# A change to a kernel

A Trainium2 kernel in Tile. Each change is traced through the code before it is run; then its result is given, and at the end why.

## The inputs

The reference program's inputs, by name, type and shape:

~~~text
x: float32 [2708, 256]
adj: float32 [2708, 2708]
L0_gnn_W: float32 [256, 256]
L0_gnn_B: float32 [256]
L0_ffn_Wg: float32 [256, 8]
L0_ffn_bg: float32 [8]
L0_ffn_W1: float32 [8, 256, 1024]
L0_ffn_b1: float32 [8, 1024]
L0_ffn_W2: float32 [8, 1024, 256]
L0_ffn_b2: float32 [8, 256]
L1_gnn_W: float32 [256, 256]
L1_gnn_b: float32 [256]
L1_ffn_W1: float32 [256, 1024]
L1_ffn_b1: float32 [1024]
L1_ffn_Wg: float32 [1024, 8]
L1_ffn_bg: float32 [8]
L1_ffn_Wd: float32 [8, 1024, 256]
L1_ffn_bd: float32 [8, 256]
L2_gnn_W: float32 [256, 256]
L2_gnn_attn_src: float32 [1, 256]
L2_gnn_attn_dst: float32 [1, 256]
L2_ffn_Wr: float32 [256, 8]
L2_ffn_br: float32 [8]
L2_ffn_W1: float32 [8, 256, 512]
L2_ffn_b1: float32 [8, 512]
L2_ffn_W2: float32 [8, 512, 256]
L2_ffn_b2: float32 [8, 256]
L2_ffn_gamma: float32 [256]
L2_ffn_beta: float32 [256]
L3_gnn_W: float32 [256, 256]
L3_gnn_a_l: float32 [4, 64]
L3_gnn_a_r: float32 [4, 64]
L3_ffn_weight: float32 [256, 256]
L3_ffn_bias: float32 [256]
~~~

## The kernel

This version passes the check below. Parts that the changes do not touch are left out, as marked.

~~~python
from contextlib import ExitStack
import concourse.bass as bass
import concourse.tile as tile
from concourse import mybir
from concourse.masks import make_identity
from concourse._compat import with_exitstack
F32 = mybir.dt.float32
U8 = mybir.dt.uint8
I32 = mybir.dt.int32
AF = mybir.ActivationFunctionType
ALU = mybir.AluOpType
AX = mybir.AxisListType
P = 128
N = 2708
D = 256
DC = D // P
E = 8
NT = (N + P - 1) // P
W = 512
Q = P // 4
FULL, LAST = N // P, N % P
SKIP = Q - LAST
assert 0 < LAST <= Q and FULL == NT - 1
GROUPS = [range(0, 9), range(9, 16), range(16, NT)]
# ... lines 25 to 34 left out
def load_tiles(nc, dst, tiles, src, first=0):
# ... lines 36 to 48 left out
def adj_ffn4(ctx: ExitStack, tc: tile.TileContext, a: dict, out: bass.AP):
    nc = tc.nc
    v, s, g, te = nc.vector, nc.scalar, nc.gpsimd, nc.tensor
# ... lines 52 to 55 left out
    def psum_pool(stack, tmp, acc):
        pools["psum"] = stack.enter_context(
            tc.tile_pool(name="psum", reuse_waits="tile", bufs=1, space=bass.MemoryType.PSUM))
# ... lines 59 to 117 left out
        for _ in range(3):
# ... lines 119 to 122 left out
    def stats(tiles, src=None, by_log=False):
        G = len(tiles)
# ... lines 125 to 147 left out
    def turn_to(xT, xn, r, bank=None):
# ... lines 149 to 153 left out
        for tiles in FOURS:
# ... lines 155 to 186 left out
    def times(xT, k, r, w_sb, n, bank=None):
# ... lines 188 to 218 left out
        for q, k, c0, w in parts:
            nc.sync.dma_start(dst[q * Q : q * Q + LAST, k : k + w],
                              a["adjT"][FULL * P :, c0 : c0 + w])
    def last_product(p, q, weights, k, values, stop=True):
        te.matmul(p, lhsT=weights[q * Q : q * Q + LAST, k : k + P],
                  rhs=values[q * Q : q * Q + LAST, : p.shape[1]], start=False, stop=stop,
                  tile_position=(q * Q, 0))
# ... lines 226 to 278 left out
    def route(pool, hot, G, first_row, last_rows, known):
# ... lines 280 to 290 left out
        te.matmul(q, lhsT=before, rhs=m, start=True, stop=False)
# ... lines 292 to 302 left out
        at = pool.tile([P, G, len(hot)], F32, name="r_at")
# ... lines 304 to 310 left out
    def blocks(pool, brief, known, NB, B, name, done=None, full=False, least=0):
# ... lines 312 to 317 left out
        for i, (start, held) in enumerate(known[:-1]):
# ... lines 319 to 343 left out
        v.tensor_tensor(hot, bi.to_broadcast([P, NB, E]),
                        end[:, None, :].to_broadcast([P, NB, E]), ALU.is_ge)
# ... lines 346 to 352 left out
        v.tensor_tensor(hot, eb.to_broadcast([P, NB, E]),
                        count[:, None, :E].to_broadcast([P, NB, E]), ALU.is_equal)
        part = brief.tile([P, NB, K, E], F32, name="b_part", tag="b_part" + name, bufs=1)
        v.tensor_tensor(part, hot[:, :, None, :].to_broadcast([P, NB, K, E]),
                        vec[:, None, :, :].to_broadcast([P, NB, K, E]), ALU.mult)
        of = pool.tile([P, NB, K, 1], F32, name="b_of", tag="b_of" + name)
        v.tensor_reduce(of, part, AX.X, ALU.add)
        of = of.rearrange("p b k o -> p b (k o)")
        pos = pool.tile([P, NB, M], F32, name="b_pos", tag="b_pos" + name)
        v.tensor_tensor(eb, bi, of[:, :, 0:1], ALU.add)
        v.scalar_tensor_tensor(pos, eb.to_broadcast([P, NB, M]), float(B),
                               lane[:, None, :M].to_broadcast([P, NB, M]), op0=ALU.mult, op1=ALU.add)
        row = pool.tile([P, NB, M], F32, name="b_row", tag="b_row" + name)
        step = pool.tile([P, NB, M], F32, name="b_step", tag="b_step" + name)
        ix = pool.tile([P, NB, M], I32, name="b_ix", tag="b_ix" + name)
        v.tensor_tensor(row, pos, of[:, :, 1:2].to_broadcast([P, NB, M]), ALU.add)
        for i in range(1, len(known) - 1):
            v.tensor_tensor(step, pos, of[:, :, 2 * i : 2 * i + 1].to_broadcast([P, NB, M]), ALU.is_ge)
            v.tensor_tensor(step, step, of[:, :, 2 * i + 1 : 2 * i + 2].to_broadcast([P, NB, M]),
# ... lines 372 to 378 left out
        v.tensor_tensor(step, pos, of[:, :, K - 1 : K].to_broadcast([P, NB, M]), ALU.is_ge)
        v.scalar_tensor_tensor(ix, step, 1e7, row, op0=ALU.mult, op1=ALU.add)
        return ei, ix, end[:, E - 1 :], nb[:, :, 0]
    scattered = {}
    def scatter(dst, ix, src, bound, group):
# ... lines 384 to 388 left out
        scattered.setdefault(group, []).append(i.ins)
# ... lines 390 to 402 left out
    def expert_of(item):
        return nc.values_load(item[0][0][0:1, item[1] : item[1] + 1], engines=[mybir.EngineType.SP],
                              min_val=0, max_val=E - 1,
                              skip_runtime_bounds_check_because="at most E - 1 by a minimum")
    class Blocks:
        def __init__(self, pool, given, weights):
            self.pool, self.given = pool, given
            self.weights, self.ahead, self.rows, self.at = weights, [], [], [0, 0]
            self.late = None
            self.ik, self.ok = "taken0", "given0"
        def fetch(self, item):
            self.ahead.append(self.weights(self.at[0], expert_of(item)))
            self.at[0] += 1
        def fetch_rows(self, item):
            (_, ix, *_), b, past, src, full = item
            pool, bufs = (self.pool, 2) if self.at[1] % 5 < 2 else (self.late, 3)
            self.at[1] += 1
# ... lines 420 to 422 left out
            for k in range(ix.shape[2]):
                gather(xs[:, k, :], src, ix[:, b, k : k + 1], src.shape[0] - 1, self.ik, past)
            self.rows.append((xs, ix.shape[2]))
        def turn(self, pool, rows, after=None):
            xs, n = rows
            xT = pool.tile([P, DC, 2 * P], F32, name="xTs", bufs=2)
            p = pools["psum"].tile([P, W], F32, name="turned", bufs=1)
            for k in range(n):
                for c in range(DC):
                    i = te.transpose(p[:, (c * 2 + k) * P : (c * 2 + k + 1) * P],
# ... lines 433 to 439 left out
        def run(self, pool, items, during=None, after=None):
# ... lines 441 to 448 left out
            for n in range(len(items)):
# ... lines 450 to 458 left out
                for f in range(HC):
                    if f % 2 == 0:
                        p = ps_acc().rearrange("p (k t) -> p k t", k=2)
                    for c in range(DC):
                        te.matmul(p[:, f % 2, : m * P], lhsT=w1[:, c, f * P : (f + 1) * P],
# ... lines 464 to 470 left out
                for k in range(m):
                    for f in range(HC):
                        te.matmul(q[:, k, :], lhsT=hT[:, f, k * P : (k + 1) * P], rhs=w2[:, f, :],
# ... lines 474 to 476 left out
                    scatter(self.given, xs[:, k, D : D + 1].bitcast(I32), y[:, k, :],
                            self.given.shape[0] - 1, self.ok)
# ... lines 479 to 482 left out
    class Units(Blocks):
        def __init__(self, pool, given, weights, hidden):
# ... lines 485 to 488 left out
            self.hs = [pool.tile([P, HC * P], F32, name="hs", tag="hs", bufs=3) for _ in range(3)]
# ... lines 490 to 492 left out
        def fetch_names(self, item):
            (_, ix, *_), b, past, src, full = item
            m = self.names[:, self.places[0], :]
            self.places[0] += 1
            i = gather(m, src, ix[:, b, :], src.shape[0] - 1, self.ik, past)
            if self.got is not None:
                after(i, self.got)
            self.named.append((m, src.shape[0]))
        def fetch_rows(self):
# ... lines 502 to 508 left out
            self.rows.append((m, h))
        def turn(self, pool, h):
            hT = pool.tile([P, HC, P], F32, name="hTs", bufs=3)
            for f in range(0, HC, 4):
                p = ps_acc()
                for i in range(4):
                    te.transpose(p[:, i * P : (i + 1) * P], h[:, (f + i) * P : (f + i + 1) * P], ident)
                s.copy(hT[:, f : f + 4, :], p.rearrange("p (f t) -> p f t", f=4))
# ... lines 517 to 522 left out
        def more(self, weights=True):
# ... lines 524 to 530 left out
        def run(self, pool, items, during=None):
# ... lines 532 to 537 left out
            while self.rows:
                w2, hT = self.ahead.pop(0), turned
                m, _ = self.rows.pop(0)
# ... lines 541 to 547 left out
                q = pools["psum"].tile([P, W], F32, name="yacc", bufs=2)[:, :D]
                for f in range(HC):
                    te.matmul(q, lhsT=hT[:, f, :], rhs=w2[:, f, :], start=(f == 0), stop=(f == HC - 1))
                v.tensor_tensor(y, q, w2[:, HC, :], ALU.add)
                v.tensor_scalar(y, y, m[:, 1:2], None, op0=ALU.mult)
                scatter(self.given, m[:, 0:1].bitcast(I32), y, self.given.shape[0] - 1, self.ok)
# ... lines 554 to 561 left out
    def blocks_left(used, most):
        return nc.values_load(used[0:1, :], engines=mybir.ALL_ENGINES, min_val=0, max_val=most,
                              skip_runtime_bounds_check_because="a sum of block numbers")
# ... lines 565 to 577 left out
    before = const.tile([P, P], F32, name="before")
    v.memset(before, 1.0)
    g.affine_select(before, before, pattern=[[1, P]], compare_op=ALU.is_gt, fill=0.0, base=0,
                    channel_multiplier=-1)
# ... lines 582 to 594 left out
    held = sum(rows(t) for q in GROUPS[:-1] for t in q)
    NA, MOST = 9, (2 * N + E * (P - 1)) // (2 * P)
    assert NA <= -(-(2 * held - E * (2 * P - 1)) // (2 * P))
    ALWAYS, HALVES = 13, 2
    with ExitStack() as l0:
        hw = l0.enter_context(tc.tile_pool(name="h0", side="right", reuse_waits="tile", bufs=1))
# ... lines 601 to 612 left out
        gate, gnn, sums = ExitStack(), ExitStack(), ExitStack()
        tp = gate.enter_context(tc.tile_pool(name="t0", reuse_waits="tile", bufs=2))
        gp = gnn.enter_context(tc.tile_pool(name="g0", reuse_waits="tile", bufs=3))
        w_sb = gp.tile([P, DC, D], F32, name="L0_gnn_W", bufs=1)
        first = nc.sync.dma_start(w_sb, a["L0_gnn_W"].rearrange("(c p) n -> p c n", p=P))
# ... lines 618 to 625 left out
        def send(tiles):
            G = len(tiles)
# ... lines 628 to 637 left out
            for i, t in enumerate(tiles):
# ... lines 639 to 644 left out
                for c in range(DC):
                    made = te.matmul(p[:r, :E], lhsT=xT[:, c, :r], rhs=wg[:, c, :],
                                   start=(c == 0), stop=(c == DC - 1))
                gated.append(made.ins.name)
# ... lines 649 to 654 left out
            for i, t in enumerate(tiles):
# ... lines 656 to 659 left out
        gsum = sums.enter_context(
            tc.tile_pool(name="gsum", reuse_waits="tile", bufs=1, space=bass.MemoryType.PSUM))
        centre(w_sb)
        def front(t0):
# ... lines 664 to 670 left out
            for i, t in enumerate(tiles):
# ... lines 672 to 682 left out
        for tiles in GROUPS:
            end = tiles is GROUPS[-1]
            own = [(t, (t - tiles[0]) * P, P) for t in tiles if t < FULL]
            c0, w = tiles[0] * P, own[-1][1] + P
            pairs = banks(tiles)
            acc = [gsum.tile([P, 2, D], F32, name="acc2", bufs=(GMAX + 1) // 2) for _ in pairs]
            places = {n: (n // 2 % 4, n // 8 * 2 + n % 2) for n in range(len(own))}
            begin = tiles is GROUPS[0]
            for j in range(FULL):
                r = rows(j)
                ad = gp.tile([P, GMAX * P], F32, name="adrow", bufs=5)[:r, :w]
                i = nc.sync.dma_start(ad, a["adjT"][j * P : j * P + r, c0 : c0 + w])
                after(i, reads[-1] if reads else first.ins.name)
                reads.append(i.ins.name)
# ... lines 697 to 703 left out
                if j == (FULL - 2 if begin else 12):
                    cols = [gp.tile([P, GMAX * P], F32, name=name, tag=name, bufs=bufs)[
                        :, : (1 + max(k for _, k in places.values())) * P]
                            for name, bufs in (("adrow", 5), ("y", 3), ("wt", 4))]
                    last_rows(cols[0], [(places[n][0], places[n][1] * P, c0 + n * P,
                                         min(2, len(own) - n) * P) for n in range(0, len(own), 2)], g)
                    weigh(*cols, P)
                    for n, t, _ in by_turns(own):
# ... lines 712 to 716 left out
                for p, pair in zip(acc, pairs):
                    for n in pair:
                        if n == len(own):
                            continue
                        _, k, q = own[n]
                        te.matmul(p[:q, n - pair[0], :], lhsT=wt[:, k : k + q],
                                  rhs=msg[:r, j, :], start=(j == 0 and n == pair[0]),
                                  stop=(j == FULL - 1 and n == pair[-1]))
                if end and j == 2:
# ... lines 726 to 732 left out
                    v.tensor_tensor(x[:LAST, FULL, :], x[:LAST, FULL, :], last, ALU.add)
                if end and j == NT - 5:
                    past = list(scattered["taken0"])
                    items = [(full, b, past, taken[0][: 2 * held], True) for b in range(NA)]
# ... lines 737 to 740 left out
            for p, pair in zip(acc, pairs):
                if pair[0] == len(own):
                    continue
                t, m, q = own[pair[0]][0], len(pair), own[pair[-1]][2]
                v.tensor_tensor(x[:q, t : t + m, :], x[:q, t : t + m, :], p[:q, :m, :], ALU.add)
            if end:
# ... lines 747 to 749 left out
                hc = l0.enter_context(
                    tc.tile_pool(name="c0", side="right", reuse_waits="tile", bufs=1))
                hcs.append(hc)
                own_rows.append(behind_gate.enter_context(
                    tc.tile_pool(name="x0", reuse_waits="tile", bufs=1)))
# ... lines 755 to 763 left out
        halves = blocks(hw, hc, known, E, P, "C", done=twice)
        too_many = count_left(hw, (used, ALWAYS), (halves[2], HALVES))
# ... lines 766 to 769 left out
        halves = [(halves, b, past, taken[0], False) for b in range(E)]
        items += rest[:ALWAYS] + halves[:HALVES]
        more = rest[ALWAYS:] + halves[HALVES:]
# ... lines 773 to 775 left out
        parts = [(j, c0) for j in range(NT) for c0 in (0, N // 2)]
# ... lines 777 to 779 left out
        def beside(b):
            if b == NA + 3:
                left.append(blocks_left(too_many, MOST))
            while read:
                j, c0, ad = read.pop(0)
                r, sums = rows(j), cs[:, c0 : c0 + N // 2]
# ... lines 786 to 789 left out
            while parts and len(read) < (3 if b < NA else 2):
                j, c0 = parts.pop(0)
                ad = hp.tile([P, N // 2], F32, name="adhalf", bufs=3)
                behind_outputs(nc.sync.dma_start(
                    ad[: rows(j)], a["adjT"][j * P : j * P + rows(j), c0 : c0 + N // 2]))
                read.append((j, c0, ad))
        work0.run(hc, items, beside, gated[-3])
        assert not parts and not read
        work0.run_rest(hc, more, left[0])
        for q, t0, t1 in ((P, 0, FULL), (LAST, FULL, NT)):
            d = ps_tmp()
            for t in range(t0, t1):
                i = te.matmul(d[:q, t : t + 1], lhsT=cs[:, t * P : t * P + q], rhs=ones,
# ... lines 803 to 807 left out
    mp = ctx.enter_context(tc.tile_pool(name="mask", reuse_waits="tile", bufs=1))
    mask = mp.tile([P, NT, N], U8, name="mask")
    diag = mp.tile([P, NT, P], U8, name="diag")
    known = [(None, none)]
    held = sum(rows(t) for q in GROUPS1[:-1] for t in q)
    NA, MOST = 9, (N - E) // P + E + 1
    assert NA <= -(-(held - E * (P - 1)) // P)
    ALWAYS = 15
    with ExitStack() as l1:
# ... lines 817 to 820 left out
        hw = l1.enter_context(tc.tile_pool(name="h1", side="right", reuse_waits="tile", bufs=1))
# ... lines 822 to 827 left out
        gate, gnn, sums = ExitStack(), ExitStack(), ExitStack()
        gt = gate.enter_context(tc.tile_pool(name="g1c", reuse_waits="tile", bufs=2))
        gp = gnn.enter_context(tc.tile_pool(name="g1", reuse_waits="tile", bufs=2))
# ... lines 831 to 837 left out
        def both(tiles):
            for t0 in tiles[::2]:
                two = range(t0, min(t0 + 2, tiles[-1] + 1))
                o = hw.tile([P, 2, 2 * D], F32, name="both", tag="hs", bufs=3)
                for i in load_tiles(nc, o, two, given[0].rearrange("(n k) d -> n (k d)", k=2), t0):
                    behind(i, scattered["given0"])
                for some, r in ([(two, P)] if rows(two[-1]) == P else
                                [(two[:-1], P), (two[-1:], rows(two[-1]))]):
                    if not some:
                        continue
                    xs = x[:r, some[0] : some[-1] + 1, :]
                    for k in range(2):
                        i = v.tensor_tensor(xs, xs, o[:r, some[0] - t0 : some[-1] + 1 - t0,
# ... lines 851 to 856 left out
        def send1(tiles):
            G = len(tiles)
# ... lines 859 to 863 left out
            for i0 in range(0, G, 2):
# ... lines 865 to 874 left out
                for f in range(HC):
                    q = f % 4 * Q
                    te.matmul(p[q : q + Q, :w], lhsT=wg[:, f, :], rhs=hT[:, f, :w],
                              start=(f < 4), stop=(f >= HC - 4), tile_position=(0, q))
                lT = gt.tile([P, 2 * P], F32, name="lT", bufs=1)
                s.copy(lT[:, :w], p[:, :w])
                p = ps_tmp()
                for i, k, r in own:
                    o = p[:r, (i - i0) * E : (i - i0 + 1) * E]
                    te.matmul(o, lhsT=lT[:, k : k + r], rhs=fold[:, :E], start=True, stop=True)
# ... lines 885 to 908 left out
            for i, t in enumerate(tiles):
# ... lines 910 to 912 left out
        gsum = sums.enter_context(
            tc.tile_pool(name="gsum", reuse_waits="tile", bufs=1, space=bass.MemoryType.PSUM))
# ... lines 915 to 918 left out
        for tiles in GROUPS1:
            end = tiles is GROUPS1[-1]
            own = [(t, (t - tiles[0]) * P, P) for t in tiles if t < FULL]
            c0, w = tiles[0] * P, own[-1][1] + P
            pairs = banks(tiles)
            acc = [gsum.tile([P, 2, D], F32, name="acc2", bufs=4) for _ in pairs]
# ... lines 925 to 931 left out
            for j in [*range(12), FULL, *range(12, FULL)]:
# ... lines 933 to 938 left out
                if j < FULL:
                    i = nc.sync.dma_start(ad, a["adjT"][j * P : j * P + r, c0 : c0 + w])
                    reads.append(i.ins.name)
                else:
                    last_rows(ad, [(q, 0, c0, w) for q in range(P // Q)], v)
                v.tensor_scalar(mask[:r, j, c0 : c0 + w], ad, 0.0, None, op0=ALU.is_gt)
# ... lines 945 to 948 left out
                if end and j == NT - 5:
                    past = list(scattered["taken1"])
                    work1.begin([(full, b, past, taken[1][:held], True) for b in range(NA)])
                if end and j == 2:
# ... lines 953 to 955 left out
                    v.tensor_scalar(mask[:, :FULL, FULL * P :], cols[:, :FULL, SKIP:], 0.0, None,
                                    op0=ALU.is_gt)
                    own_cols = cols[:, FULL, SKIP:]
                    v.tensor_scalar(mask[:, FULL, FULL * P :], own_cols, 0.0, None, op0=ALU.is_gt)
                    v.tensor_tensor(own_cols, own_cols, fold[:, :LAST], ALU.add)
                    v.tensor_scalar(diag[:, FULL, :LAST], own_cols, 0.0, None, op0=ALU.is_gt)
                    last = last_sums(acc[-1].rearrange("p k d -> p (k d)"), cols,
                                     lambda j, r: sup[:r, j, :], D)
                    grow(last[:, None, :], FULL, 1, LAST)
# ... lines 965 to 969 left out
                for p, pair in zip(acc, pairs):
                    for n in pair:
                        if n == len(own):
                            continue
                        _, k, q = own[n]
                        te.matmul(p[:q, n - pair[0], :], lhsT=ad[:, k : k + q],
                                  rhs=sup[:r, j, :], start=(j == 0 and n == pair[0]),
                                  stop=(j == FULL - 1 and n == pair[-1]))
            for p, pair in zip(acc, pairs):
                if pair[0] < len(own):
                    t, m = own[pair[0]][0], len(pair)
                    grow(p[:, :m, :], t, m, P)
            if end:
# ... lines 983 to 985 left out
                wbs["pool"] = l1.enter_context(
                    tc.tile_pool(name="w1", side="right", reuse_waits="tile", bufs=1))
                hc = l1.enter_context(
                    tc.tile_pool(name="c1", side="right", reuse_waits="tile", bufs=1))
# ... lines 990 to 998 left out
        more = [(rest, b, past, taken[1], False) for b in range(ALWAYS, MOST - NA)]
        left = []
        def beside(b):
            if b == NA + 4:
                left.append(blocks_left(too_many, MOST))
# ... lines 1004 to 1011 left out
    def row_scores(kept, scores, t0, n):
        p = ps_tmp()
        te.transpose(p[:n, :P], scores, ident)
        er = w_l1[:n, 0, :P]
        s.copy(er, p[:n, :P])
        nc.sync.dma_start(kept.rearrange("t h c -> (t h) c")[t0 : t0 + n, :], er)
    def row_read(dst, kept, h, t0, n):
        nc.sync.dma_start(dst.rearrange("p (t c) -> p t c", c=P), kept[t0 : t0 + n, h : h + 1, :]
                          .rearrange("t h c -> h t c").to_broadcast([P, n, P]))
# ... lines 1021 to 1023 left out
    def in_order(first, engines):
        was = {}
        for i in nc.cur_bb.bb.instructions[first:]:
# ... lines 1027 to 1031 left out
    NH, DK, WIDE = 4, D // 4, 2 * W
    with tc.tile_pool(name="t3", reuse_waits="tile", bufs=1) as t3:
        arena = t3.tile([P, DC * N], F32, name="arena")
# ... lines 1035 to 1037 left out
        sums = ExitStack()
# ... lines 1039 to 1048 left out
        xnT = arena.rearrange("p (c n) -> p c n", c=DC)
# ... lines 1050 to 1054 left out
        earlier = tp.tile([P, E, E], F32, name="earlier")
        v.tensor_tensor(earlier, count[:, None, :E].to_broadcast([P, E, E]),
                        count[:, :E, None].to_broadcast([P, E, E]), ALU.is_lt)
        with tc.tile_pool(name="g2", reuse_waits="tile", bufs=1) as gp:
            hh = gp.tile([P, NT, D + 1], F32, name="hh")
            G = gp.tile([P, NT, 1], F32, name="G")
# ... lines 1061 to 1063 left out
            for tiles in FOURS:
# ... lines 1065 to 1074 left out
                xT = gp.tile([P, DC, W], F32, name="xT4", bufs=2)
# ... lines 1076 to 1082 left out
                for i, (t, k, r) in enumerate(own):
                    ps.append(times(xT, k, r, w_l2, D + 2, ps_acc()))
# ... lines 1085 to 1090 left out
                for i, (p, (t, k, r)) in enumerate(zip(ps, own)):
# ... lines 1092 to 1113 left out
            def turned(t, q, summed=None):
# ... lines 1115 to 1120 left out
                for c in range(DC):
                    te.transpose(p[:, c * P : c * P + q], xn[:, c * P : (c + 1) * P], ident[:q, :q])
                    dst, src = xnT[:, c, t * P : t * P + q], p[:, c * P : c * P + q]
                    if summed is None:
                        s.copy(dst, src)
# ... lines 1126 to 1128 left out
            for c in range(DC):
                te.matmul(p[:, :E], lhsT=all_ones, rhs=wr[:, c, :], start=(c == 0), stop=(c == DC - 1))
# ... lines 1131 to 1135 left out
            for n in (5, 5, 5, 4, 2):
                own = [(t, (t - t0) * P, P) for t in range(t0, t0 + n)]
                c0, w = t0 * P, n * P
                t0 += n
                acc = [ps_acc() for _ in own]
                for j in range(NT):
                    r = P
                    e = gp.tile([P, 5 * P], F32, name="e", bufs=4)
                    v.scalar_tensor_tensor(e[:r, :w], Rb[:r, c0 : c0 + w], G[:r, j, :],
                                           mask[:r, j, c0 : c0 + w], op0=ALU.max, op1=ALU.mult)
                    for n, ((t, k, q), p) in enumerate(zip(own, acc)):
                        if j == FULL:
                            last_product(p[:, : D + 1], n % 4, e, k, hh[:, FULL, :])
                        else:
                            te.matmul(p[:, : D + 1], lhsT=e[:, k : k + q], rhs=hh[:, j, :],
# ... lines 1151 to 1153 left out
                made = [result(t, q, p) for (t, k, q), p in zip(own, acc)]
                if c0 == 0:
# ... lines 1156 to 1158 left out
                    es = gp.tile([P, NT, Q], F32, name="es")
                    v.tensor_tensor(es[:, :FULL], Rb[:, None, N - Q : N].to_broadcast([P, FULL, Q]),
                                    G[:, :FULL].to_broadcast([P, FULL, Q]), ALU.max)
                    v.tensor_tensor(es[:, :FULL], es[:, :FULL], mask[:, :FULL, N - Q :], ALU.mult)
                    v.scalar_tensor_tensor(es[:LAST, FULL], Rb[:LAST, N - Q : N], G[:LAST, FULL],
                                           mask[:LAST, FULL, N - Q :], op0=ALU.max, op1=ALU.mult)
                    made.append(result(FULL, LAST, last_sums(
                        ps_tmp(), es, lambda j, r: hh[:r, j, :], D + 1)))
                if t0 == FULL:
                    break
                for it in made:
# ... lines 1170 to 1172 left out
                    todo.append(rest)
                    seen += 1
            assert not todo and seen == SUMMED
            logits = ps_tmp()[:, :E]
            te.matmul(logits, lhsT=all_ones[:1, :], rhs=br[:1, :], start=True, stop=False)
            xb = gp.tile([P, DC], F32, name="xb", bufs=2)
            v.tensor_reduce(xb, xsum, AX.X, ALU.add)
            for c in range(DC):
                te.matmul(logits, lhsT=xb[:, c : c + 1].to_broadcast([P, P]), rhs=wr[:, c, :],
# ... lines 1182 to 1185 left out
            for i, (t, q, _) in enumerate(made):
                for c in range(DC):
                    te.matmul(p[:, c : c + 1], lhsT=x[:q, t, c * P : (c + 1) * P],
# ... lines 1189 to 1192 left out
            for c in range(DC):
                te.matmul(logits, lhsT=xb[:, c : c + 1].to_broadcast([P, P]), rhs=wr[:, c, :],
# ... lines 1195 to 1203 left out
            them = keys[:, None, :].to_broadcast([P, E, E])
            it = keys[:, :, None].to_broadcast([P, E, E])
# ... lines 1206 to 1211 left out
            v.tensor_tensor(picked, rank.rearrange("p e o -> p o e").to_broadcast([P, 2, E]),
                            count[:, :2, None].to_broadcast([P, 2, E]), ALU.is_equal)
            at = gp.tile([P, 2, 1], F32, name="at")
            o = gp.tile([P, 2, E], F32, name="oe")
            v.tensor_tensor(o, picked, count[:, None, :E].to_broadcast([P, 2, E]), ALU.mult)
            v.tensor_reduce(at, o, AX.X, ALU.add)
            ix = tp.tile([P, 2], I32, name="ix")
            v.tensor_copy(ix, at[:, :, 0])
# ... lines 1220 to 1225 left out
            two = gp.tile([P, 2, 1], F32, name="two")
            o = gp.tile([P, 2, E], F32, name="oe")
            v.tensor_tensor(o, picked, keys[:, None, :].to_broadcast([P, 2, E]), ALU.mult)
# ... lines 1229 to 1234 left out
            v.tensor_tensor(wts[:, 1, :], wts[:, 1, :], wts[:, 0, :], ALU.mult)
            for it in made:
                turned(*it[:2])
        g3 = ExitStack()
        gp = g3.enter_context(tc.tile_pool(name="g3", reuse_waits="tile", bufs=1))
        wh = gp.tile([P, NT, NH, DK + 1], F32, name="wh")
        g.memset(wh[:, NT - 1], 0.0)
        G = gp.tile([P, NT, NH, 1], F32, name="G")
        slow = arena[:, : 4 * WIDE].rearrange("p (b k n) -> p b k n", b=2, k=2)
        dT = arena[:, 4 * WIDE : 4 * WIDE + 2 * W].rearrange("p (b n) -> p b n", b=2)
        stretches = [[(c, W) for c in (c0, c0 + W)] for c0 in range(0, N - WIDE, WIDE)]
        rest = N - len(stretches) * WIDE
        first = (rest // 2 + P - 1) // P * P
        stretches.append([(N - rest, first), (N - rest + first, rest - first)])
# ... lines 1249 to 1254 stand in the diff
            for k in range(2):
                dst = slow[:, m % 2, k, : n * P]
                if step != "exp":
                    row_read(dst, kept3, 2 * pair + k, halves[0][0] // P, n)
                if step != "read":
                    lnexp(dst, dst, AF.Exp, scale=0.8)
        def factors(t0, t1):
            lnexp(G[:, t0:t1, :, 0], wh[:, t0:t1, :, DK], AF.Exp, scale=-0.8)
            lnexp(wh[:, t0:t1, :, DK], wh[:, t0:t1, :, DK], AF.Exp)
        H2 = 512
        H2C = H2 // P
        yp = ExitStack()
        ypool = yp.enter_context(tc.tile_pool(name="y3", side="right", reuse_waits="tile", bufs=1))
        with tc.tile_pool(name="h2", reuse_waits="tile", bufs=2) as hp:
# ... lines 1269 to 1275 left out
            for k, e in enumerate(chosen):
                nc.sync.dma_start(w1[:, k], a["L2_ffn_W1"][bass.ds(e, 1)].rearrange(
                    "e (c p) h -> p (e c) h", p=P))
            for k, e in enumerate(chosen):
                nc.sync.dma_start(w2[:, k], a["L2_ffn_W2"][bass.ds(e, 1)].rearrange(
                    "e (c p) d -> p (e c) d", p=P))
            for k in range(2):
                o = hp.tile([P, H2C, E], F32, name="ob")
                v.tensor_tensor(o, b1.rearrange("p e f -> p f e"),
                                picked[:, k : k + 1, :].to_broadcast([P, H2C, E]), ALU.mult)
# ... lines 1286 to 1293 left out
            te.transpose(p[:E, :P], wd[:, 0, :], ident)
# ... lines 1295 to 1297 left out
            te.matmul(p[:, :D], lhsT=wT, rhs=b2, start=True, stop=True)
            bias = hp.tile([P, D], F32, name="b2w", bufs=1)
            v.tensor_copy(bias, p[:, :D])
            def units(c0, w):
                hT = []
                for k in range(2):
                    h = hp.tile([P, H2C, W], F32, name="hT", bufs=2)
                    i = hidden(h, xnT, w1[:, k], lambda f: b1s[:, k, f : f + 1], c0, w, H2C)
                    hT.append(h)
                return hT, i
            def outputs(own, hT, y):
                for i, (t, q0, r) in enumerate(own):
                    p = ps_acc()
                    for k in range(2):
                        for f in range(H2C):
                            te.matmul(p[:r, :D], lhsT=hT[k][:, f, q0 : q0 + r], rhs=w2[:, k, f, :],
# ... lines 1314 to 1318 left out
            def finish(own, y, by_log=False):
                tiles = [t for t, _, _ in own]
# ... lines 1321 to 1324 left out
                for i, (t, q0, r) in enumerate(own):
# ... lines 1326 to 1328 left out
                    made.append(o)
# ... lines 1330 to 1332 left out
                for (t, q0, r), o in zip(own, made):
                    grown(t, r, o)
                    yield
                rstd.append(stats(tiles, by_log=by_log)[1])
# ... lines 1337 to 1342 left out
            def front(own):
# ... lines 1344 to 1347 left out
                def turn(i, r):
                    xTs.append(gp.tile([P, DC, P], F32, name="xT3", bufs=3))
                    turn_to(xTs[i][:, :, :r], x[:r, own[i][0], :], r)
                turn(0, own[0][2])
                for i, (t, k, r) in enumerate(own):
# ... lines 1353 to 1357 left out
                    s.activation(wh[:r, t, :, :DK], p[:, :D].rearrange("p (h d) -> p h d", h=NH),
                                 AF.Copy, scale=one)
                    s.activation(wh[:r, t, :, DK], p[:, D : D + NH], AF.Copy, scale=one)
                    s.activation(sc[:r, i, :], p[:, D + NH :], AF.Copy, scale=one)
                yield
                if own[-1][0] == FULL:
                    spread_out(wh[:, FULL].rearrange("p h d -> p (h d)"))
# ... lines 1365 to 1367 left out
            def at_once(steps):
                for _ in steps:
                    pass
            was = None
            parts = CHUNKS[:-2] + [(CHUNKS[-2][0], 3 * P), (CHUNKS[-2][0] + 3 * P, W + CHUNKS[-1][1] - 3 * P)]
            for c0, w in parts:
                own = tiles_of(c0, w)
                end = c0 + w == N
                hT, i = units(c0, w)
                if end:
                    pin(i.ins.name)
                    rows_of(0, "both")
                    factors(0, was[0][0][0])
                if was is not None:
                    at_once(finish(*was, end))
                y = ypool.tile([P, 4, D], F32, name="y", bufs=2)
                outputs(own, hT, y)
                if was is not None:
                    at_once(front(was[0]))
# ... lines 1387 to 1392 stand in the diff
        sums.close()
        with tc.tile_pool(name="g3e", reuse_waits="tile", bufs=1) as ge, ExitStack() as sums:
            psum_pool(sums, 2, 0)
            wf = mat(ge, "L3_ffn_weightT", D)
            bf = row_bc(ge, "L3_ffn_bias", D, into=b_l1)
            def close(oT, hf, t, k, q):
                p = ps_tmp()
                for pair in range(2):
                    te.transpose(p[:q, pair * P : (pair + 1) * P], oT[:, pair, hf, k : k + q], ident)
                te.transpose(p[:q, D : D + P], dT[:, hf, k : k + q], ident)
                rs = small.tile([P, NH], F32, name="rs4")
                v.reciprocal(rs[:q], p[:q, D : D + P].rearrange("p (h z) -> p h z", z=Q)[:, :, 0])
                o = work.tile([P, D], F32, name="o")[:q]
                v.tensor_tensor(o.rearrange("p (h d) -> p h d", h=NH),
                                p[:q, :D].rearrange("p (h d) -> p h d", h=NH),
                                rs[:q, :, None].to_broadcast([q, NH, DK]), ALU.mult)
# ... lines 1409 to 1413 left out
            def last(tiles):
                for g0 in range(0, len(tiles), 4):
                    some = tiles[g0 : g0 + 4]
                    c0 = some[0] * P
                    xT = ge.tile([P, WIDE], F32, name="e", bufs=8).rearrange("p (c n) -> p c n", c=DC)
                    own = tiles_of(c0, some[-1] * P + rows(some[-1]) - c0)
                    by = stats(some, by_log=True)[1]
                    for t, k, r in own:
                        turn_to(xT[:, :, k : k + r], x[:r, t, :], r)
                    for t, k, r in own:
                        g.tensor_tensor(x[:r, t, :], x[:r, t, :], bf[:r], ALU.add)
                    for i, (t, k, r) in enumerate(own):
                        p = times(xT, k, r, wf, D)
                        o = work.tile([P, D], F32, name="o")
                        v.scalar_tensor_tensor(o[:r], p, by[:r, i : i + 1], x[:r, t, :], op0=ALU.mult,
                                               op1=ALU.add)
                        nc.sync.dma_start(out[t * P : t * P + r, :], o[:r])
            def scaled(j):
                for h in range(NH):
                    s.activation(wh[:, j, h, :DK], wh[:, j, h, :DK], AF.Copy,
                                 scale=wh[:, j, h, DK : DK + 1])
            def last_stretch():
                own = was[0]
                yield from finish(*was, True)
                yield from front(own)
                factors(own[0][0], own[-1][0] + 1)
                for t, _, _ in own:
                    scaled(t)
                    yield
            def closing(oT, hf, t, k, q):
                p = ps_tmp()
                for pair in range(2):
                    te.transpose(p[:q, pair * P : (pair + 1) * P], oT[:, pair, hf, k : k + q], ident)
                te.transpose(p[:q, D : D + P], dT[:, hf, k : k + q], ident)
                yield
                rs = small.tile([P, NH], F32, name="rs4")
                v.reciprocal(rs[:q], p[:q, D : D + P].rearrange("p (h z) -> p h z", z=Q)[:, :, 0])
                o = work.tile([P, D], F32, name="o")[:q]
                for h in range(NH):
                    s.activation(o[:, h * DK : (h + 1) * DK], p[:q, h * DK : (h + 1) * DK],
                                 AF.Copy, scale=rs[:q, h : h + 1])
                e = work.tile([P, D], F32, name="elu_e")[:q]
                s.activation(e, o, AF.Relu, scale=-1.0)
# ... lines 1457 to 1469 left out
                turn_to(xT[:, :, :q], x[:q, t, :], q)
                yield
                p = times(xT, 0, q, wf, D)
                yield
                o = work.tile([P, D], F32, name="o")[:q]
                v.scalar_tensor_tensor(o, p, mv[:q, 1:2], bf[:q], op0=ALU.mult, op1=ALU.add)
                v.tensor_tensor(o, o, x[:q, t, :], ALU.add)
                nc.sync.dma_start(out[t * P : t * P + q, :], o)
            def centred():
                centre(wf)
                yield
            AHEAD = 2
            slots = [(m, j) for m in range(len(turns)) for j in range(NT)]
            scores, active, waiting = {}, [], [(1, last_stretch()), (19, centred())]
# ... lines 1484 to 1491 stand in the diff
                    e = pool.tile([P, WIDE], F32, name="e", bufs=bufs)
                    v.scalar_tensor_tensor(e[:, :w], slow[:, m % 2, k, :w], G[:, j, 2 * pair + k, :],
                                           mask[:, j, c0 : c0 + w], op0=ALU.max, op1=ALU.mult)
                    scores[n].append(e)
            places = [0]
            begun = len(nc.cur_bb.bb.instructions)
            for n in range(AHEAD):
                make(n)
            for j in range(4):
                scaled(j)
            for now, (m, j) in enumerate(slots):
                halves, pair = turns[m]
                c0 = halves[0][0]
                if now + AHEAD < len(slots):
                    make(now + AHEAD)
                if j == 0:
                    num = pools["psum"].tile([P, 2, W], F32, name="num", bufs=2)
                    den = pools["psum"].tile([P, W], F32, name="den", bufs=2)
                    held = []
                    if m + 1 < len(turns):
                        rows_of(m + 1, "read")
                if j == 8 and m + 1 < len(turns):
                    rows_of(m + 1, "exp")
# ... lines 1515 to 1541 stand in the diff
                    if next(steps, "end") == "end":
                        active.remove(steps)
                if j < NT - 1:
                    continue
                if m == 0:
                    assert not active and not waiting
                    yp.close()
                    more_e.append(sums.enter_context(
                        tc.tile_pool(name="e3", side="right", reuse_waits="tile", bufs=1)))
                if pair == 0:
                    oT = ge.tile([P, 2, 2, W], F32, name="oT", bufs=1)
                for hf, (h0, q) in enumerate(halves):
                    s.copy(oT[:, pair, hf, :q], num[:, hf, :q])
                    z, y = 2 * Q * hf, 2 * Q * pair
                    s.copy(dT[y : y + 2 * Q, hf, :q], den[z : z + 2 * Q, :q])
                if pair == 0:
                    continue
                own = [(hf, t, k, r) for hf, half in enumerate(halves)
                       for t, k, r in tiles_of(*half)]
                if m + 1 < len(turns):
                    waiting += [(now + 2 + 5 * i // 2, closing(oT, *it)) for i, it in enumerate(own)]
            assert not active and not waiting
# ... lines 1564 to 1568 left out
            for h0, q in turns[-1][0]:
                last([t for t, _, _ in tiles_of(h0, q)])
# ... lines 1571 to 1577 left out
def kernel(**inputs):
# ... lines 1579 to 1590 left out
    given["L1_ffn_Wd"] = wd.reshape(E, -1, P // Q, Q, D).transpose(0, 2, 1, 3, 4).reshape(wd.shape)
    def by_partition(w):
        return w.reshape(E, -1, P, w.shape[-1]).transpose(0, 2, 1, 3).reshape(E, P, -1)
# ... lines 1594 to 1602 left out
    for name, z in laid.items():
        z = np.ascontiguousarray(z)
        arrays[f"in_{name}"] = z
        aps[name] = nc.dram_tensor(f"in_{name}", z.shape, mybir.dt.from_np(z.dtype),
# ... lines 1607 to 1612 left out
~~~

## The check

Each version is built for the chip and then run in the instruction-level simulator with its race detector on. The run must end, and the outputs must be finite and agree with the reference within bounds. A version can fail by a data race, a semaphore race, a deadlock, NaN or inf, wrong values, a read of memory that it has not written, or a refusal by the build. The simulator fills memory that was never written with NaN and refuses most reads of bytes that still belong to an earlier tile. Tile gives a tile its slot at its first write; tiles of one tag take their slots in the order in which the code first writes them, while other ready work may be reordered; a deadlock over slots is found when the kernel is built.

## Change 1, to the kernel above

~~~diff
--- before.py
+++ after.py
@@ -1249,6 +1249,19 @@
         turns = [(halves, pair) for halves in stretches for pair in range(2)]
         def width(m):
             return sum(q for _, q in turns[m][0])
+        corner = arena[:, 4 * WIDE + 2 * W :].bitcast(U8)
+        assert sum(halves[0][1] // 2 for halves in stretches) <= corner.shape[1]
+        corner_at = [sum(h[0][1] // 2 for h in stretches[:n]) for n in range(len(stretches))]
+        def quarters(halves):
+            return [(2 * hf + u, hf, h0 + u * (q // 2), u * (q // 2), q // 2) for u in range(2)
+                    for hf, (h0, q) in enumerate(halves)]
+        def last_mask():
+            g.memset(corner, 0)
+            for n, halves in enumerate(stretches):
+                for z, _, c, _, w in quarters(halves):
+                    z *= Q
+                    g.tensor_copy(corner[z : z + LAST, corner_at[n] : corner_at[n] + w],
+                                  mask[z : z + LAST, FULL, c : c + w])
         def rows_of(m, step):
             halves, pair = turns[m]
             n = (width(m) + P - 1) // P
@@ -1387,6 +1400,8 @@
                     for t in range(NT) if was[0][0][0] == 0 else ():
                         r = rows(t)
                         g.tensor_copy(mask[:, t, t * P : t * P + r], diag[:, t, :r])
+                        if t == FULL:
+                            last_mask()
                 if end:
                     factors(was[0][0][0], own[0][0])
                 was = (own, y)
@@ -1484,8 +1499,22 @@
             more_e = []
             def make(n):
                 m, j = slots[n]
-                (c0, _), pair, w = turns[m][0][0], turns[m][1], width(m)
+                halves, pair = turns[m]
+                c0, w = halves[0][0], width(m)
                 scores[n] = []
+                if j == FULL:
+                    e = ge.tile([P, WIDE], F32, name="e", bufs=8)
+                    w = halves[0][1] // 2
+                    own = e[:, : 2 * w].rearrange("p (k n) -> p k n", k=2)
+                    for z, _, c, _, _ in quarters(halves):
+                        z *= Q
+                        s.copy(own[z : z + Q], slow[z : z + Q, m % 2, :, c - c0 : c - c0 + w])
+                    at = corner_at[m // 2]
+                    for k in range(2):
+                        v.scalar_tensor_tensor(own[:, k, :], own[:, k, :], G[:, j, 2 * pair + k, :],
+                                               corner[:, at : at + w], op0=ALU.max, op1=ALU.mult)
+                        scores[n].append(own[:, k, :])
+                    return
                 for k in range(2):
                     places[0] += 1
                     pool, bufs = ((more_e[0], 2) if more_e and places[0] % 5 == 0 else (ge, 8))
@@ -1515,27 +1544,39 @@
                 if m == 0 and j + 4 < was[0][0][0]:
                     scaled(j + 4)
                 es = scores.pop(now)
-                for hf, (h0, q) in enumerate(halves):
-                    for k, e in enumerate(es):
-                        some, at = ((slice(0, P), None) if j < FULL else
-                                    (slice(hf * Q, hf * Q + LAST), (hf * Q, k * DK)))
-                        te.matmul(num[k * DK : (k + 1) * DK, hf, :q],
-                                  lhsT=wh[some, j, 2 * pair + k, :DK],
-                                  rhs=e[some, h0 - c0 : h0 - c0 + q],
-                                  start=(j == 0), stop=(j == NT - 1), tile_position=at)
-                held.append((j, slice(0, P) if j < FULL else slice(2 * Q, 2 * Q + LAST), es))
+                if j < FULL:
+                    for hf, (h0, q) in enumerate(halves):
+                        for k, e in enumerate(es):
+                            te.matmul(num[k * DK : (k + 1) * DK, hf, :q],
+                                      lhsT=wh[:, j, 2 * pair + k, :DK],
+                                      rhs=e[:, h0 - c0 : h0 - c0 + q], start=(j == 0), stop=False)
+                    held.append((j, es))
+                else:
+                    for z, hf, _, n, w in quarters(halves):
+                        some = slice(z * Q, z * Q + LAST)
+                        for k, e in enumerate(es):
+                            te.matmul(num[k * DK : (k + 1) * DK, hf, n : n + w],
+                                      lhsT=wh[some, j, 2 * pair + k, :DK], rhs=e[some, :w],
+                                      start=False, stop=True, tile_position=(z * Q, k * DK))
                 if j % 2 or j == NT - 1:
-                    for i, some, es in held:
+                    for i, was_e in held:
                         for hf, (h0, q) in enumerate(halves):
-                            for k, e in enumerate(es):
+                            for k, e in enumerate(was_e):
                                 z = Q * (2 * hf + k)
                                 te.matmul(den[z : z + Q, :q],
-                                          lhsT=wh[some, i, 2 * pair + k, DK : DK + 1]
-                                          .to_broadcast([some.stop - some.start, Q]),
-                                          rhs=e[some, h0 - c0 : h0 - c0 + q],
-                                          start=(i == 0), stop=(i == NT - 1),
-                                          tile_position=(some.start, z))
+                                          lhsT=wh[:, i, 2 * pair + k, DK : DK + 1].to_broadcast([P, Q]),
+                                          rhs=e[:, h0 - c0 : h0 - c0 + q], start=(i == 0), stop=False,
+                                          tile_position=(0, z))
                     held = []
+                if j == FULL:
+                    for z, hf, _, n, w in quarters(halves):
+                        some = slice(z * Q, z * Q + LAST)
+                        for k, e in enumerate(es):
+                            y = Q * (2 * hf + k)
+                            te.matmul(den[y : y + Q, n : n + w],
+                                      lhsT=wh[some, j, 2 * pair + k, DK : DK + 1]
+                                      .to_broadcast([LAST, Q]), rhs=e[some, :w],
+                                      start=False, stop=True, tile_position=(z * Q, y))
                 while waiting and waiting[0][0] <= now:
                     active.append(waiting.pop(0)[1])
                 for steps in list(active):
~~~

### Trace

1. The diff, hunk by hunk.
 - Hunk 1 adds `corner`, a U8 view of `arena[:, 4 * WIDE + 2 * W :]`, the offsets `corner_at`, `quarters`, and `last_mask`, which writes `corner` on GpSimd from `mask[.., FULL, ..]`.
 - Hunk 2 calls `last_mask()` after the diagonal copy with `t == FULL`, inside the layer-2 loop over `parts`.
 - Hunk 3 gives `make` a branch for `j == FULL`: one `e` tile of tag "e", four ScalarE copies out of `slow`, and two vector instructions with `corner` as the mask.
 - Hunk 4 splits the `num` and `den` products. Tiles 0 to 20 use full rows, and tile 21 uses four row tiles at `z * Q` writing column quarters.

2. Constants: N = 2708, so FULL = 21, LAST = 20, NT = 22, Q = 32, W = 512, WIDE = 1024. The range(0, 1684, 1024) gives stretches at 0 and 1024, each with two halves of 512. The rest is 660 and first is (330 + 127) // 128 * 128 = 384, so the last stretch is (2048, 384), (2432, 276). There are six turns.

3. Does `corner` fit? `arena` holds DC * N = 5416 floats. The view starts at 4096 + 1024 = 5120, leaving 296 floats or 1184 bytes. The offsets are 0, 256, 512 and the total is 704, so the assertion holds. `slow` ends at 4096 and `dT` at 5120, so neither overlaps `corner`.

4. Quarters of the last stretch: z=0 takes columns 2048..2240, z=1 takes 2240..2432, z=2 takes 2432..2570, z=3 takes 2570..2708. The widths are 192, 192, 138, 138. Corner writes go to 512..704 or 512..650 in partitions 32z..32z+19. Everything else in `corner` is zero from the memset. Input and output start in the same quadrant, and GpSimd touches SBUF only, which is legal.

5. Are the mask rows present in all four quadrants? `last_rows(ad, [(q, 0, c0, w) for q in range(P // Q)], v)` fills four groups for columns below 2688. For the last 20 columns, `mask[:, FULL, FULL * P :]` is written from `own_cols`, whose load is left out. The diagonal copy is over all partitions and precedes `last_mask()` at t = 21, so the own-column block comes from `diag[:, FULL, :LAST]`. The order between copy and read is a tracked dependency on `mask`. What the fourth group of `own_cols` holds is not printed.

6. Who else owns the bytes of `corner`? Earlier the code says `xnT = arena.rearrange("p (c n) -> p c n", c=DC)`. Channel chunk c=1 begins at float 2708, so float 5120 is node 5120 - 2708 = 2412. `corner` is therefore exactly `xnT[:, 1, 2412:2708]`. The question is whether `xnT` is dead when `last_mask` runs.

7. Trips of the loop over `parts`. By `CHUNKS[:-2]` and the two replacements, with chunks of W, the parts are (0,512), (512,512), (1024,512), (1536,512), (2048,384), (2432,276).
 - Trip 1: `units(0, 512)` reads `xnT`; `was` is None, so no diagonal copies; `was` becomes the tiles starting at 0.
 - Trip 2: `units(512, 512)`, then finish, outputs, front. `was[0][0][0] == 0` is true, so the copies for t = 0..21 are traced and at 21 `last_mask()` issues `g.memset(corner, 0)` and twelve copies.
 - Trip 5: `units(2048, 384)` calls `hidden(h, xnT, w1[:, k], ..., c0, w, H2C)`, which covers nodes 2048..2431. Nodes 2412..2431 in chunk 1 now come from `corner`.
 - Trip 6: `units(2432, 276)` reads nodes 2432..2707; all 276 have chunk 1 replaced.

8. Could something refill `xnT` between? Its writers are `turned(...)`, the last being `for it in made: turned(*it[:2])`, inside the g2 block before this loop. The passing code reuses the arena only on the last trip: `if end: pin(i.ins.name)` followed by `rows_of(0, "both")`, after that trip's `units`. The new write has no such condition and comes four trips earlier.

9. Could scheduling save it? The dependency follows trace order: the memset waits for earlier readers of those bytes, and later readers wait for the memset and copies. So the later matmuls read the mask bytes in an ordered way. This is no race, no unwritten read and no deadlock. Bytes of 0 or 1 read as floats are 0 or at most about 2.4e-38, finite and effectively zero. 296 nodes lose 128 of their 256 normalised features in both chosen experts. Those rows' outputs are wrong before layer 3, and layer 3 reads them in tiles 18 to 21 as neighbours too.

10. The new branch of `make`. For z=3 of the last stretch, c - c0 = 522 and the slice is 522..714. `rows_of` fills n = 6 tiles, 768 columns, so the read is of written bytes. Columns past 138 are never used as `rhs=e[some, :w]`. The four copies cover all 128 partitions of `own`, so the vector instruction reads nothing unwritten. Both of its SBUF tensors start at partition 0, and `G` is a [P, 1] scalar. At m even and odd, `corner_at[m // 2]` picks the right stretch.

11. The `num` and `den` flags. At j = 0 each bank region starts over its full `:q`; at j = 21 the quarters are disjoint and have `start=False`. Every column gets tile 21 exactly once: 256 + 256, 192 + 192 or 138 + 138. On even j the `held` list carries over; j = 20 stays held and is flushed at j = 21, before the quarter products of `den`. Counted by columns, the sums are complete.

12. Row tiles and PSUM banks. z=0 and z=1 both write `num[.., 0, ..]` from row tiles 0 and 32, and in `den` all four row tiles write one bank. The Trainium skill's PSUM page warns that different row tiles must not write one bank and quadrant at the same time, and Tile gives only queue order between TensorE writes. The old code kept `num` on one row tile per bank and `den` on row tile 64 alone. Here z=0 and z=1 hit the same quadrant with two z=2 products between. A collision on silicon is possible; whether the detector models two TensorE writes this way is not shown.

13. Weighing. The clobber of `xnT[:, 1, 2412:]` is certain on every schedule, finite and ordered. The row-tile collision is only possible, and depends on what the detector counts. The forecast is that the run ends with finite outputs that disagree with the reference, wrong values from the early `last_mask()`. The PSUM overlap is the second candidate.

Verdict before the run: it gives wrong values (chance of passing: 4 in 100).

### Result

The version failed with a data race.

~~~text
PsumBankConflict: PSUM bank conflict (core 0): PE WRITE(num_11618) and the earlier PE WRITE(num_11618) both use PSUM bank 0, partitions 0-31, and nothing orders them: the earlier instruction is PE instruction #4017 and engine PE is only synchronized with PE instructions through #3993. PSUM collision: two Tensor Engine matmuls from different row tiles (stationary operands at SBUF partitions 0 and 32, tiling mode 32x64) write the same PSUM bank quadrant (partitions 0-63 and 0-63) without ordering. The PE array runs different row tiles of one tiling mode concurrently; on trn2 this is NRT error 1004 (PSUM_COLLISION) at 4 or more fp32 columns per matmul and silently wrong sums at 1-2 columns.
Prior Instruction I-12044 :  PE Matmult wait:S[DVE_49]>=2116 out=[dt.float32@num_11618_set:[[1024, 64], [1, 256]]] in=[dt.float32@e_12008_set:[[1024, 20], [1, 256]], dt.float32@wh_10437_set+5460:[[5720, 20], [1, 64]]] start_tensor_calc=False stop_tensor_calc=True tile_size=(32, 64) tile_position=(0, 0) 
Current Instruction I-12048 :  PE Matmult out=[dt.float32@num_11618_set+256:[[1024, 64], [1, 256]]] in=[dt.float32@e_12008_set+32768:[[1024, 20], [1, 256]], dt.float32@wh_10437_set+188500:[[5720, 20], [1, 64]]] start_tensor_calc=False stop_tensor_calc=True tile_size=(32, 64) tile_position=(32, 0) 
~~~

## Trying a fix

Step 12 found it: #4017, z=0, and its successor at num_11618+256, z=1, share bank 0, partitions 0-31; PE knows only #3993. `den` repeats this. One row tile per (half, head) separates quadrants; `corner` moves to spent `diag` for room, also curing steps 6 to 9.

~~~diff
--- before.py
+++ after.py
@@ -1250,14 +1250,14 @@
         def width(m):
             return sum(q for _, q in turns[m][0])
-        corner = arena[:, 4 * WIDE + 2 * W :].bitcast(U8)
-        assert sum(halves[0][1] // 2 for halves in stretches) <= corner.shape[1]
-        corner_at = [sum(h[0][1] // 2 for h in stretches[:n]) for n in range(len(stretches))]
+        corner = diag.rearrange("p t c -> p (t c)")
+        assert sum(halves[0][1] for halves in stretches) <= corner.shape[1]
+        corner_at = [sum(h[0][1] for h in stretches[:n]) for n in range(len(stretches))]
         def quarters(halves):
-            return [(2 * hf + u, hf, h0 + u * (q // 2), u * (q // 2), q // 2) for u in range(2)
-                    for hf, (h0, q) in enumerate(halves)]
+            return [(2 * hf + k, hf, k, h0, q) for hf, (h0, q) in enumerate(halves)
+                    for k in range(2)]
         def last_mask():
             g.memset(corner, 0)
             for n, halves in enumerate(stretches):
-                for z, _, c, _, w in quarters(halves):
+                for z, _, _, c, w in quarters(halves):
                     z *= Q
                     g.tensor_copy(corner[z : z + LAST, corner_at[n] : corner_at[n] + w],
@@ -1275,4 +1275,8 @@
             lnexp(G[:, t0:t1, :, 0], wh[:, t0:t1, :, DK], AF.Exp, scale=-0.8)
             lnexp(wh[:, t0:t1, :, DK], wh[:, t0:t1, :, DK], AF.Exp)
+            if t1 == NT:
+                for z in (Q, 3 * Q):
+                    for h in (0, 2):
+                        v.tensor_copy(G[z : z + Q, FULL, h, :], G[z : z + Q, FULL, h + 1, :])
         H2 = 512
         H2C = H2 // P
@@ -1505,14 +1509,12 @@
                 if j == FULL:
                     e = ge.tile([P, WIDE], F32, name="e", bufs=8)
-                    w = halves[0][1] // 2
-                    own = e[:, : 2 * w].rearrange("p (k n) -> p k n", k=2)
-                    for z, _, c, _, _ in quarters(halves):
+                    w = halves[0][1]
+                    for z, _, k, c, _ in quarters(halves):
                         z *= Q
-                        s.copy(own[z : z + Q], slow[z : z + Q, m % 2, :, c - c0 : c - c0 + w])
+                        s.copy(e[z : z + Q, :w], slow[z : z + Q, m % 2, k, c - c0 : c - c0 + w])
                     at = corner_at[m // 2]
-                    for k in range(2):
-                        v.scalar_tensor_tensor(own[:, k, :], own[:, k, :], G[:, j, 2 * pair + k, :],
-                                               corner[:, at : at + w], op0=ALU.max, op1=ALU.mult)
-                        scores[n].append(own[:, k, :])
+                    v.scalar_tensor_tensor(e[:, :w], e[:, :w], G[:, j, 2 * pair, :],
+                                           corner[:, at : at + w], op0=ALU.max, op1=ALU.mult)
+                    scores[n].append(e)
                     return
                 for k in range(2):
@@ -1553,10 +1555,9 @@
                     held.append((j, es))
                 else:
-                    for z, hf, _, n, w in quarters(halves):
+                    for z, hf, k, _, q in quarters(halves):
                         some = slice(z * Q, z * Q + LAST)
-                        for k, e in enumerate(es):
-                            te.matmul(num[k * DK : (k + 1) * DK, hf, n : n + w],
-                                      lhsT=wh[some, j, 2 * pair + k, :DK], rhs=e[some, :w],
-                                      start=False, stop=True, tile_position=(z * Q, k * DK))
+                        te.matmul(num[k * DK : (k + 1) * DK, hf, :q],
+                                  lhsT=wh[some, j, 2 * pair + k, :DK], rhs=es[0][some, :q],
+                                  start=False, stop=True, tile_position=(z * Q, k * DK))
                 if j % 2 or j == NT - 1:
                     for i, was_e in held:
@@ -1570,12 +1571,10 @@
                     held = []
                 if j == FULL:
-                    for z, hf, _, n, w in quarters(halves):
+                    for z, _, k, _, q in quarters(halves):
                         some = slice(z * Q, z * Q + LAST)
-                        for k, e in enumerate(es):
-                            y = Q * (2 * hf + k)
-                            te.matmul(den[y : y + Q, n : n + w],
-                                      lhsT=wh[some, j, 2 * pair + k, DK : DK + 1]
-                                      .to_broadcast([LAST, Q]), rhs=e[some, :w],
-                                      start=False, stop=True, tile_position=(z * Q, y))
+                        te.matmul(den[z * Q : (z + 1) * Q, :q],
+                                  lhsT=wh[some, j, 2 * pair + k, DK : DK + 1]
+                                  .to_broadcast([LAST, Q]), rhs=es[0][some, :q],
+                                  start=False, stop=True, tile_position=(z * Q, z * Q))
                 while waiting and waiting[0][0] <= now:
                     active.append(waiting.pop(0)[1])
~~~

Each `num` bank and `den` quadrant now takes tile 21 from one row tile. `corner` needs 1408 of the 2816 bytes of `diag`, whose last printed read precedes `last_mask()`, so `xnT` stays whole. `G` of tile 21 is folded per group before its only use. Risks: a left-out reader of `diag`, a group that `spread_out` does not fill, and a detector that minds row tiles sharing a bank across quadrants. A pass is likelier than not. Chance of passing: 77 in 100.

The patched version passed the check.

The run confirms that no row-tile conflict is left for this check; the patched version was not run on a chip. The patch cures the reported fault by placement and adds no wait between the row tiles. It gives up the column quarters. The forecast's "Each `num` bank" taking tile 21 "from one row tile" is false: row tiles `2 * hf` and `2 * hf + 1` share the bank of `num[:, hf, :]`, in different quadrants. In `den` all four row tiles share one bank, each in its own quadrant. The check accepts this, but it does not meet the whole-bank rule of the vendor guide named below, so the pass does not settle that rule for a chip.

## Why change 1 failed

By the message and the Trainium skill's PSUM page, two different row tiles of one tiling mode may not write one bank and quadrant unordered; disjoint columns do not help. Before, tile 21 used row tile `hf * Q` per `num` bank and 64 throughout `den`. The page measured error 1004 from 4 columns; these have 256, so overlap could harm a chip. The vendor guide it quotes forbids different row tiles the whole bank at the same time.

The trace in hindsight. Step 12 had the pair, "z=0 and z=1 hit the same quadrant", then said that "whether the detector models two TensorE writes this way is not shown", and step 13 called it "only possible". The check counts a bank conflict as a data race, and nothing printed makes one row tile's product wait for the other's. Step 13 should have ranked it as a pair without order on any schedule, since a race detector needs no actual overlap in time.

Steps 7 to 9 and 13 called the overwrite certain and made wrong values from it the forecast. The overlap arithmetic holds: float 5120 is `xnT[:, 1, 2412]`. But no error was sized against the check's bounds, and the definition of `CHUNKS` is left out. The failing version's values were not reported, and the patched version moves `corner` into `diag` together with the row-tile repair. Its pass therefore does not show whether the overwrite alone would have failed the check.

To carry over. When a product is split over 32-row tiles, list for each row tile the PSUM bank and quadrants it writes: two different row tiles of one tiling mode in one bank and quadrant with only queue order between them are a conflict, even at disjoint columns. To keep to the vendor guide as well, do not let different row tiles access one bank at the same time, whatever the quadrants.
